# A change to a kernel

A Trainium2 kernel in Tile. Each change is traced through the code before it is run; then its result is given, and at the end why.

## The inputs

The reference program's inputs, by name, type and shape:

~~~text
L0_attn_x: float32 [4, 2048, 256]
L0_attn_Wq: float32 [256, 256]
L0_attn_Wk: float32 [256, 256]
L0_attn_Wv: float32 [256, 256]
L0_attn_Wb: float32 [16, 256]
L0_attn_Wo: float32 [256, 256]
L0_attn_conv_q: float32 [256, 4]
L0_attn_conv_k: float32 [256, 4]
L0_attn_conv_v: float32 [256, 4]
L0_attn_o_norm_w: float32 [16]
L0_ffn_gate_w: float32 [32, 256]
L0_ffn_gate_bias: float32 [32]
L0_ffn_expert_gate: float32 [32, 128, 256]
L0_ffn_expert_up: float32 [32, 128, 256]
L0_ffn_expert_down: float32 [32, 256, 128]
L0_ffn_shared_gate: float32 [256, 256]
L0_ffn_shared_up: float32 [256, 256]
L0_ffn_shared_down: float32 [256, 256]
L1_attn_A_log: float32 [16]
L1_attn_B: float32 [16, 256]
L1_attn_C: float32 [256, 16]
L1_attn_D: float32 [256]
L1_attn_W_delta: float32 [256, 256]
L1_attn_b_delta: float32 [256]
L1_ffn_weight: float32 [256, 256]
L1_ffn_bias: float32 [256]
~~~

## The kernel

This version passes the check below. Parts that the changes do not touch are left out, as marked.

~~~python
import itertools
from contextlib import ExitStack, nullcontext
import numpy as np
import concourse.bacc as bacc
import concourse.bass as bass
import concourse.tile as tile
from concourse import mybir
from concourse._compat import with_exitstack
from concourse.bass_utils import run_bass_kernel_spmd
from concourse.ap import dram_disjoint_views
from concourse.masks import make_identity
F32 = mybir.dt.float32
I32 = mybir.dt.int32
U32 = mybir.dt.uint32
AF = mybir.ActivationFunctionType
ALU = mybir.AluOpType
AX = mybir.AxisListType
PSUM = bass.MemoryType.PSUM
DRAM = bass.MemoryType.DRAM
P = 128
NB, SEQ, DM = 4, 2048, 256
NC2 = DM // P
NH, HD = 16, 16
T = 128
NBLK = SEQ // T
TOK = NB * T
C = 16
NF, NU = 2, 4
NK = NF * NU
HH = 4
NP = NH // 2
NE, NSH = 32, 2
NEX = NE + NSH
NG, GE = 4, NE // 4
NST = 16
TOPK = 8
NGRP = 2
GB = NBLK // NGRP
TR = 2 * P
REG = TOK * GB + TR
NTILE = TOK * GB * TOPK // TR + NE
NTC = -(-NTILE // P)
NROW = NE * REG + TR
XB = 2
AHEAD = 0.8
EB = 2
KC = 4
QB = 32
MAGIC = 1.5 * 2.0**20
class Shared:
    def __init__(self, ctx, tc, a):
        nc = tc.nc
        self.nc, self.tc, self.a = nc, tc, a
        self.const = ctx.enter_context(tc.tile_pool(name="const", bufs=1))
        self.dram = ctx.enter_context(tc.tile_pool(name="scratch", bufs=2, space=DRAM))
        self.ident = self.const.tile([P, P], F32, name="ident")
        make_identity(nc, self.ident)
        self.eps5 = self.fill("eps5", 1e-5)
    def fill(self, name, value, shape=(P, 1), pool=None):
        t = (pool or self.const).tile(list(shape), F32, name=name)
        self.nc.gpsimd.memset(t, value)
        return t
    def load(self, name, shape, src, pool=None):
        t = (pool or self.const).tile(shape, F32, name=name)
        self.nc.sync.dma_start(t, src)
        return t
def weave(main, *others):
    steps, points = main
    left = [[g, n, 0, start, share] for g, n, start, share in others]
    for j, _ in enumerate(steps):
        for l in left:
            g, n, done, start, share = l
            goal = n * ((j + 1) / points - start) / share
            while l[2] < goal and g is not None and l[2] < n:
                if next(g, l) is l:
                    l[0] = g = None
                    break
                l[2] += 1
    for l in left:
        if l[0] is not None:
            for _ in l[0]:
                pass
class Layer:
    def __init__(self, ctx, tc, sh, psum):
        pool = lambda name, bufs, **k: ctx.enter_context(tc.tile_pool(name=name, bufs=bufs, **k))
        self.sh, self.nc, self.psum = sh, tc.nc, psum
        self.work = pool("lwork", 2)
        self.small = pool("lsmall", 2)
    def layernorm(self, x):
        nc, small = self.nc, self.small
        st = small.tile([P, NB, 6], F32, name="st")
        mv = small.tile([P, NB, 2], F32, name="mv")
        for b in range(NB):
            nc.vector.bn_stats(st[:, b, :], x[:, b, :])
            nc.vector.bn_aggr(mv[:, b, :], st[:, b, :])
        yield
        rs = small.tile([P, NB], F32, name="rs")
        nc.scalar.activation(rs, mv[:, :, 1], AF.Sqrt, bias=self.sh.eps5)
        nc.vector.reciprocal(rs, rs)
        xn = self.work.tile([P, NB, DM], F32, name="xn", bufs=2)
        for b in range(NB):
            nc.vector.tensor_scalar(
                xn[:, b, :], x[:, b, :], mv[:, b, 0:1], rs[:, b : b + 1],
                op0=ALU.subtract, op1=ALU.mult,
            )
        yield
        return xn
    def transposed(self, xn):
        nc = self.nc
        xt = self.work.tile([P, NC2, TOK], F32, name="xt", bufs=2)
        for c in range(NC2):
            ps = self.psum.tile([P, TOK], F32, name="xps", tag="mm")
            for b in range(NB):
                nc.tensor.transpose(
                    ps[:, b * P : (b + 1) * P], xn[:, b, c * P : (c + 1) * P], self.sh.ident
                )
            nc.scalar.copy(xt[:, c, :], ps)
            yield
        return xt
def delta_layer(sh, nblk, layer, psum, done, others):
    nc, tc, a = sh.nc, sh.tc, sh.a
    with ExitStack() as ctx:
        pool = lambda name, bufs, **k: ctx.enter_context(tc.tile_pool(name=name, bufs=bufs, **k))
        const = pool("dconst", 1)
        work = pool("dwork", 2)
        small = pool("dsmall", 2)
        pst = pool("dstate", 1, space=PSUM)
        pc = pool("dchunk", 2, space=PSUM)
        def load(name, shape, src):
            return sh.load(name, shape, src, pool=const)
        def load_x(i):
            x = layer.work.tile([P, NB, DM], F32, name="x", bufs=XB)
            nc.sync.dma_start(x, a["x"].rearrange("b (n p) d -> n p b d", p=P)[i])
            return x
# ... lines 135 to 147 left out
        tm = [const.tile([P, 2, NP, NB, 2 * C], F32, name=f"tm{j}") for j in range(2)]
        for t in tm:
            nc.gpsimd.memset(t, 0.0)
        state = const.tile([P, 2, 2, NC2, P], F32, name="state")
        nc.vector.memset(state, 0.0)
        sps = [pst.tile([P, 2, NC2, P], F32, name=f"sps{h}") for h in range(2)]
        halo, keys, vals, qsq, betas, lanes, outer = {}, {}, {}, {}, {}, {}, {}
        def project(i):
            xn = yield from layer.layernorm(load_x(i))
            xt = yield from layer.transposed(xn)
            kq = work.tile([P, NK, NC2, NB, C, 2], F32, name="kq", bufs=2)
            vh = work.tile([P, NK, NC2, NB, C], F32, name="vh", bufs=2)
            new_halo = work.tile([P, 3, NC2, NB, KC - 1], F32, name="halo", bufs=2)
            rq = small.tile([P, NK, NH], F32, name="rq", bufs=2)
            def chunks(t):
                return t.rearrange("p b (k t) -> p k b t", t=C)
            def conv(w, c):
                ps = psum.tile([P, TOK], F32, name="proj", tag="mm")
# ... lines 166 to 170 left out
                pre = work.tile([P, NB, T + KC - 1], F32, name="pre")
                if i == 0:
                    nc.gpsimd.memset(pre[:, :, 0 : KC - 1], 0.0)
                else:
                    nc.gpsimd.tensor_copy(pre[:, :, 0 : KC - 1], halo[i - 1][:, w, c])
                nc.scalar.copy(pre[:, :, KC - 1 :], ps.rearrange("p (b t) -> p b t", b=NB))
                nc.gpsimd.tensor_copy(new_halo[:, w, c], pre[:, :, T:])
                y = work.tile([P, NB, T], F32, name="cy", tag="t2", bufs=3)
                nc.vector.tensor_scalar(
# ... lines 180 to 187 left out
            pb = psum.tile([NH, TOK], F32, name="pb", tag="mm")
# ... lines 189 to 192 left out
            bet = layer.work.tile([NH, NB, NU, NF, C], F32, name="bet", tag="hs", bufs=2)
# ... lines 194 to 199 left out
            bscr = sh.dram.tile([NB, NU, NP, 2, NF * C], F32, name="bscr")
# ... lines 201 to 207 left out
            for c in range(NC2):
# ... lines 209 to 212 left out
                sq = layer.work.tile([P, NK, NB, C, 2], F32, name="sq", tag="tmp4", bufs=1)
                nc.scalar.square(sq, kq[:, :, c])
                ps = psum.tile([P, NK, NB, C], F32, name="pss", tag="mm")
                nc.tensor.matmul(ps, same, sq[..., 0], start=True, stop=True)
                s = work.tile([P, NK, NB, C], F32, name="knorm", bufs=2)
                nc.scalar.activation(s, ps, AF.Sqrt, bias=eps6)
                norm.append(s)
                yield
                ps = psum.tile([P, NK, P // HD], F32, name="prq", tag="mm")
                for k in range(NK):
                    nc.tensor.matmul(
                        ps[:, k, :], sq[:, k].rearrange("p b t w -> p (b t w)"), hsel,
                        start=True, stop=True,
                    )
                nc.vector.tensor_scalar(
# ... lines 228 to 231 left out
            for c in range(NC2):
                y = conv(2, c)
                act = work.tile([P, NK, NB, C], F32, name="act", tag="t2", bufs=3)
# ... lines 235 to 240 left out
        def gram(i):
            kq = keys[i]
            gscr = sh.dram.tile([NB * C, NF, NU, NP, 2, 2 * C], F32, name="gscr")
            for f in range(NF):
                gk = work.tile([P, NU, NP, 2, 2 * C], F32, name="gk", bufs=1)
                pairs = gk.rearrange("p u (c h q) r t -> p h u c (q r t)", c=NC2, h=2)
                for u0 in range(0, NU, 2):
                    kqd = work.tile([P, 2 * NC2 * NB, HH, 2 * C], F32, name="kqd", bufs=1)
                    for h in range(HH):
                        nc.gpsimd.tensor_scalar(
                            kqd[:, :, h, :],
                            kq[:, f * NU + u0 : f * NU + u0 + 2].rearrange(
# ... lines 253 to 258 left out
                    pg = [
                        psum.tile([P, 2, NC2, HH * 2 * C], F32, name=f"pg{h}", tag="mm")
                        for h in range(2)
                    ]
                    for u in range(2):
                        for c in range(NC2):
                            for h in range(2):
                                rows = slice(h * 64, (h + 1) * 64)
                                for b in range(NB):
                                    nc.tensor.matmul(
                                        pg[h][b * 32 : (b + 1) * 32, u, c],
                                        kq[rows, f * NU + u0 + u, c, b].rearrange("p t w -> p (t w)"),
                                        cols[rows, u, c, b],
                                        start=True, stop=True,
                                    )
                    for h in range(2):
# ... lines 275 to 277 left out
            lq = work.tile([P, C * P + 2 * C], F32, name="lq", bufs=1)
# ... lines 279 to 284 left out
            bt = small.tile([P, 2, NF, C], F32, name="bt")
            nc.sync.dma_start(
                bt.rearrange("p r f t -> p (r f t)"),
                betas.pop(i).rearrange("b u q r m -> (b u q) (r m)"),
            )
            lanes[i] = lq, bt
            yield
        def substitute(i):
            lq, bt = lanes.pop(i)
            def main(t):
                return t[:, 0 : C * P].rearrange("p (j u t) -> p j u t", j=C, u=NU)
            def diagonal(t):
                v = t.rearrange("p (j s) -> p s j", s=P + 2)
                return v[:, 0 : P : 2 * C, :]
            e = work.tile([P, C * P + 2 * C], F32, name="e", bufs=1)
            nc.gpsimd.memset(e, 0.0)
            gam = small.tile([P, NU, C], F32, name="gam")
            nc.vector.tensor_scalar(gam, diagonal(lq), 1e-12, None, op0=ALU.max)
# ... lines 303 to 306 left out
            ng = small.tile([P, NU, C], F32, name="ng")
# ... lines 308 to 313 left out
            )
            lqv, ev = main(lq), main(e)
            yield
            for j in range(C):
                n, m = j + 1, 2 * C - (2 * j + 1)
                t = work.tile([P, n, NU, m], F32, name="step", tag="step", bufs=2)
                nc.vector.tensor_tensor(
                    t,
                    lqv[:, j : j + 1, :, 2 * j + 1 :].broadcast_to([P, n, NU, m]),
                    ev[:, 0:n, :, 2 * j : 2 * j + 1].broadcast_to([P, n, NU, m]),
                    op=ALU.mult,
                )
                nc.vector.tensor_tensor(
                    ev[:, 0:n, :, 2 * j + 1 :], ev[:, 0:n, :, 2 * j + 1 :], t, op=ALU.add
                )
                yield
            escr = sh.dram.tile([NF, C, 2, P, 2 * C], F32, name="escr")
            for f in range(NF):
                for r in range(2):
                    nc.sync.dma_start(
                        escr[f, :, r].rearrange("j l t -> l j t"), ev[:, :, f * 2 + r, :]
                    )
            outer[i] = escr.rearrange("f j r l t -> f (j r) (l t)")
        def load_t(i, g):
            t = tm[g % 2]
            f, u = g // 2, g % 2 * 2
            for b in range(NB):
                l = (b * 32 + u * NP) * 2 * C
                nc.sync.dma_start(
                    t[b * 32 : (b + 1) * 32, :, :, b].rearrange("j u p t -> j (u p) t"),
                    outer[i][f, :, l : l + 2 * NP * 2 * C].rearrange("j (l t) -> j l t", t=2 * C),
                )
        def chain():
            parts = {0: prepare(0, 0)}
            for i in range(nblk):
                ot = work.tile([P, NC2, NB, T], F32, name="ot", bufs=1)
                for k in range(NK):
                    n = i * NK + k + 1
                    if n < nblk * NK:
                        parts[n] = prepare(*divmod(n, NK))
                        yield
                    if k % NU == 0:
                        ro = work.tile([P, NU, DM], F32, name="ro", bufs=2)
                    finish(i, k, *parts.pop(n - 1), ro[:, k % NU, :])
                    yield
                    if k % NU == NU - 1:
                        normalise(k // NU, ro, qsq[i], ot)
                        yield
                output(i, ot)
                yield
        def prepare(i, k):
            if k % 2 == 0:
                load_t(i, k // 2)
            kq, vh = keys[i], vals[i]
            tmk = tm[k // 2 % 2][:, k % 2]
            twice = work.tile([P, 2, NC2, NB * C, 2], F32, name="twice", bufs=1)
            for w, src in ((0, vh[:, k]), (1, kq[:, k, :, :, :, 0])):
                nc.gpsimd.tensor_copy(
                    twice[:, w],
                    src.rearrange("p c b t -> p c (b t)")
                    .unsqueeze(3)
                    .broadcast_to([P, NC2, NB * C, 2]),
                )
            vk = psum.tile([P, 2, NC2, P], F32, name="vk", tag="mm")
            for w in range(2):
                for c in range(NC2):
                    nc.tensor.transpose(
                        vk[:, w, c, :], twice[:, w, c].rearrange("p n r -> p (n r)"), sh.ident
                    )
            vkm = work.tile([P, 2, NP, 2, HD], F32, name="vkm")
            pairs = vk.rearrange("p w c (q r d) -> p (w c q) r d", r=2, d=HD)
            for r in range(2):
                nc.scalar.activation(
                    vkm.rearrange("p w q r d -> p (w q) r d")[:, :, r, :], pairs[:, :, r, :],
                    AF.Copy, scale=parity[:, r : r + 1],
                )
            kr = work.tile([P, 2, DM], F32, name="kr")
            for h in range(2):
                nc.scalar.activation(
                    kr[:, h, :], vk[:, 1].rearrange("p c d -> p (c d)"),
                    AF.Copy, scale=kmask[:, h : h + 1],
                )
            c0 = pc.tile([P, 2, DM], F32, name="c0")
            for p in range(NP):
                nc.tensor.matmul(
                    c0[:, :, p * 32 : (p + 1) * 32], tmk[:, p].rearrange("p b t -> p (b t)"),
                    vkm[:, :, p].rearrange("p w r d -> p w (r d)"),
                    start=(p == 0), stop=False, skip_group_check=True,
                )
            wr = work.tile([P, DM], F32, name="wr", bufs=1)
            nc.scalar.copy(wr, c0[:, 1])
            wt = psum.tile([P, NC2, NB, C, 2], F32, name="wt", tag="mm")
            for c in range(NC2):
                nc.tensor.transpose(
                    wt[:, c].rearrange("p b t w -> p (b t w)"), wr[:, c * P : (c + 1) * P],
                    sh.ident,
                )
            wq = work.tile([P, NC2, NB, C, 2], F32, name="wq")
            nc.scalar.mul(wq[..., 0], wt[..., 0], -1.0)
            nc.vector.tensor_tensor(
                wq[..., 1], kq[:, k, :, :, :, 1], wt[..., 1], op=ALU.subtract
            )
            return c0, wq, kr
        def finish(i, k, c0, wq, kr, ro):
            for c in range(NC2):
                for b in range(NB):
                    nc.tensor.matmul(
                        c0[b * 32 : (b + 1) * 32, 0, c * P : (c + 1) * P],
                        wq[:, c, b].rearrange("p t w -> p (t w)"),
                        state[:, b // 2, b % 2, c, :],
                        start=False, stop=True, skip_group_check=True,
                    )
            nc.scalar.copy(ro, c0[:, 0])
            if i == nblk - 1 and k == NK - 1:
                return
            for h2 in range(2):
                for c in range(NC2):
                    for h in range(2):
                        rows = slice(h * 64, (h + 1) * 64)
                        nc.tensor.matmul(
                            sps[h][:, h2, c, :],
                            kr[rows, h2, c * P : (c + 1) * P], ro[rows, c * P : (c + 1) * P],
                            start=(i == 0 and k == 0 and h2 == 0 and c == 0), stop=True,
                            skip_group_check=True,
                        )
            for h in range(2):
# ... lines 440 to 444 left out
        def normalise(f, ro, rq, ot):
            sq = layer.work.tile([P, NU, DM], F32, name="osq", tag="tmp4", bufs=1)
            nc.scalar.square(sq, ro)
            ss = small.tile([P, NU, NH], F32, name="oss")
            nc.vector.tensor_reduce(
                ss.rearrange("p u h -> p (u h)"),
                sq.rearrange("p u (h d) -> p (u h) d", d=HD), axis=AX.X, op=ALU.add,
            )
            nc.vector.tensor_tensor(ss, ss, rq[:, f * NU : (f + 1) * NU, :], op=ALU.add)
            nc.scalar.activation(ss, ss, AF.Sqrt, scale=1.0 / HD)
            nc.vector.reciprocal(ss, ss)
            heads = ro.rearrange("p u (h d) -> p (u h) d", d=HD)
            nc.vector.tensor_tensor(
                heads, heads,
                ss.rearrange("p u h -> p (u h)").unsqueeze(2).broadcast_to([P, NU * NH, HD]),
                op=ALU.mult,
            )
            for c in range(NC2):
                po = psum.tile([P, NU, NB, C, 2], F32, name="po", tag="mm")
                for u in range(NU):
                    nc.tensor.transpose(
                        po[:, u].rearrange("p b t w -> p (b t w)"),
                        ro[:, u, c * P : (c + 1) * P], sh.ident,
                    )
                nc.scalar.copy(
                    ot[:, c, :, f * NU * C : (f + 1) * NU * C].rearrange(
                        "p b (u t) -> p u b t", u=NU
                    ),
                    po[..., 1],
                )
        def output(i, ot):
            x = load_x(i)
            for b0 in range(0, NB, 2):
                ps = psum.tile([P, 2, DM], F32, name="pso", tag="mm")
                for j in range(2):
                    for c in range(NC2):
                        nc.tensor.matmul(
                            ps[:, j, :], ot[:, c, b0 + j, :], wo[:, c, :],
                            start=(c == 0), stop=(c == NC2 - 1),
                        )
                nc.vector.tensor_tensor(
                    x[:, b0 : b0 + 2, :], x[:, b0 : b0 + 2, :], ps, op=ALU.add
                )
            done(i, x)
        def ahead(i):
            yield from project(i)
            yield from gram(i)
            yield from substitute(i)
        for _ in ahead(0):
            pass
        steps = chain()
        for i in range(nblk):
            points = 2 * NK + 3
            block = itertools.islice(steps, points)
            side = [(ahead(i + 1), 42, 0, AHEAD)] if i + 1 < nblk else []
            weave((block, points), *side, *others(i))
        for _ in steps:
            pass
class Router:
    def __init__(self, ctx, sh, layer, xs, rt):
        nc, a, small, psum = sh.nc, sh.a, layer.small, layer.psum
        const = ctx.enter_context(sh.tc.tile_pool(name="rconst", bufs=1))
        ident = sh.ident
        def load(name, shape, src):
            return sh.load(name, shape, src, pool=const)
        gatew = load("gatew", [P, NC2, NE], a["gatew"].rearrange("(c p) e -> p c e", p=P))
        gateb = load("gateb", [P, NE], a["gateb"].partition_broadcast(P))
        lower = load("lower", [P, NG, NG], a["lower"].partition_broadcast(P))
        first = load("first", [P, NE], a["first"])
        earlier = load("earlier", [P, P], a["earlier"])
        rowno = load("rowno", [P, 1], a["rowno"])
        tileno = load("tileno", [P, NTC], a["tileno"])
        wgs = load("wgs", [P, NSH, NC2, P], a["wgs"])
        wus = load("wus", [P, NSH, NC2, P], a["wus"])
        wds = load("wds", [P, NSH, DM], a["wds"])
        ones = sh.fill("ones", 1.0, (P, P), pool=const)
        zeros = sh.fill("zeros", 0.0, (P, DM), pool=const)
        state = {}
        def choose(xt):
            pl = psum.tile([P, NB, NE], F32, name="pl", tag="mm")
            for b in range(NB):
                for k in range(NC2):
                    nc.tensor.matmul(
                        pl[:, b, :], xt[:, k, b * P : (b + 1) * P], gatew[:, k, :],
                        start=(k == 0), stop=(k == NC2 - 1),
                    )
            score = small.tile([P, NB, NE], F32, name="score", bufs=1)
            nc.scalar.activation(score, pl, AF.Sigmoid)
            choice = small.tile([P, NB, NE], F32, name="choice", bufs=1)
            nc.vector.tensor_tensor(
                choice, score, gateb.unsqueeze(1).broadcast_to([P, NB, NE]), op=ALU.add
            )
            top = small.tile([P, NB * NG, 8], F32, name="top", bufs=1)
            grp = choice.rearrange("p b (g e) -> p (b g) e", g=NG)
            for j in range(NB * NG):
                nc.vector.max(top[:, j, :], grp[:, j, :])
            yield
            gs = small.tile([P, NB, NG], F32, name="gs")
            nc.vector.tensor_tensor(
                gs.rearrange("p b g -> p (b g)"), top[:, :, 0], top[:, :, 1], op=ALU.add
            )
            rival = gs.unsqueeze(2).broadcast_to([P, NB, NG, NG])
            own = gs.unsqueeze(3).broadcast_to([P, NB, NG, NG])
            gt = small.tile([P, NB, NG, NG], F32, name="gt", bufs=1)
            eq = small.tile([P, NB, NG, NG], F32, name="eq", bufs=1)
            nc.vector.tensor_tensor(gt, rival, own, op=ALU.is_gt)
            nc.vector.tensor_tensor(eq, rival, own, op=ALU.is_equal)
# ... lines 552 to 555 left out
            gm = small.tile([P, NB * NG], F32, name="gm")
# ... lines 557 to 560 left out
            masked = small.tile([P, NB, NE], F32, name="masked", bufs=1)
# ... lines 562 to 567 left out
            best = small.tile([P, NB, 8], F32, name="best")
            rest = small.tile([P, NB, NE], F32, name="rest", bufs=1)
# ... lines 570 to 576 left out
            chosen = small.tile([P, NB, NE], F32, name="chosen", bufs=1)
            nc.vector.tensor_tensor(chosen, rest, masked, op=ALU.not_equal)
            nc.vector.tensor_tensor(rest, chosen, score, op=ALU.mult)
            tot = small.tile([P, NB], F32, name="tot")
# ... lines 581 to 583 left out
            weight = small.tile([P, NB, NE], F32, name="weight", bufs=1)
# ... lines 585 to 591 left out
        def place(i, chosen, weight, count):
            pc = psum.tile([P, NE], F32, name="pc", tag="mm")
            pr = psum.tile([P, NB, NE], F32, name="pr", tag="mm")
            nc.tensor.matmul(pc, ident, count, start=True, stop=False)
            for b in range(NB):
                nc.tensor.matmul(pc, ones, chosen[:, b, :], start=False, stop=(b == NB - 1))
            nc.tensor.matmul(
                pr, ident, count.unsqueeze(1).broadcast_to([P, NB, NE]), start=True, stop=False
            )
            nc.tensor.matmul(pr, earlier, chosen, start=False, stop=False)
            for b in range(1, NB):
                nc.tensor.matmul(
                    pr[:, b:, :], ones, chosen[:, 0 : NB - b, :], start=False, stop=(b == NB - 1)
                )
            count = small.tile([P, NE], F32, name="count")
            nc.scalar.copy(count, pc)
            yield
            row = small.tile([P, NB, NE], F32, name="place", bufs=1)
# ... lines 610 to 613 left out
            mine = small.tile([P, NB, TOPK], F32, name="mine")
            for b in range(NB):
                nc.vector.max(mine[:, b, :], row[:, b, :])
            pick = layer.work.tile([P, NB, TOPK, NE], F32, name="pick", tag="tmp4", bufs=1)
# ... lines 618 to 627 left out
            )
            places = rt["place"][i // GB].rearrange("p (i b k) -> p i b k", b=NB, k=TOPK)
            nc.vector.tensor_scalar(places[:, i % GB], mine, -1.0, None, op0=ALU.add)
            rows = small.tile([P, NB, TOPK], U32, name="rows")
            nc.vector.tensor_copy(rows, places[:, i % GB])
            yield
            return count, rows
        def stage_route(i, x, count, views):
# ... lines 636 to 639 left out
            for b in range(NB):
                yield
                for k in range(TOPK):
                    nc.gpsimd.indirect_dma_start(
                        views[(i % GB * NB + b) * TOPK + k],
                        bass.IndirectOffsetOnAxis(ap=rows[:, b, k : k + 1], axis=0),
                        xn[:, b, :], None, bounds_check=NROW - 1,
                    )
            hs = []
            for e in range(NSH):
                pg = psum.tile([P, TOK], F32, name="pg", tag="mm")
                pu = psum.tile([P, TOK], F32, name="pu", tag="mm")
# ... lines 652 to 656 left out
                h = layer.work.tile([P, TOK], F32, name="hs", bufs=2)
                nc.scalar.activation(h, pg, AF.Silu)
                nc.vector.tensor_tensor(h, h, pu, op=ALU.mult)
                hs.append(h)
                yield
            for b0 in range(0, NB, 2):
                ps = psum.tile([P, 2, DM], F32, name="pss", tag="mm")
# ... lines 664 to 672 left out
        def route(i, x):
            g = i // GB
            if i % GB == 0:
                state["views"] = dram_disjoint_views(rt["rows"][g], GB * NB * TOPK + 2 * NE + 2)
                for h in range(2):
                    nc.sync.dma_start(
                        state["views"][-1 - h][NE * REG + h * P : NE * REG + (h + 1) * P, :], zeros
                    )
                state["count"] = small.tile([P, NE], F32, name="count")
                nc.vector.memset(state["count"], 0.0)
            state["count"] = yield from stage_route(i, x, state["count"], state["views"])
            if i % GB == GB - 1:
                yield from end_group(g, state["count"], state["views"])
        self.route = route
        def end_group(g, count, views):
            pad = small.tile([P, NE], F32, name="pad", bufs=1)
            nc.vector.scalar_tensor_tensor(pad, count, -1.0, first, op0=ALU.add, op1=ALU.add)
            nc.vector.tensor_scalar(pad, pad, rowno, None, op0=ALU.add)
            padi = small.tile([P, 2, NE], U32, name="padi", bufs=1)
            nc.vector.tensor_copy(padi[:, 0], pad)
            nc.vector.tensor_scalar(padi[:, 1], pad, float(P), None, op0=ALU.add)
            for e in range(NE):
                for h in range(2):
                    nc.gpsimd.indirect_dma_start(
                        views[GB * NB * TOPK + 2 * e + h],
                        bass.IndirectOffsetOnAxis(ap=padi[:, h, e : e + 1], axis=0),
                        zeros, None, bounds_check=NROW - 1,
                    )
            yield
            tiles = small.tile([P, NE], I32, name="tiles", bufs=1)
            nc.vector.tensor_scalar(tiles, count, float(TR - 1), None, op0=ALU.add)
            nc.vector.tensor_scalar(tiles, tiles, 8, None, op0=ALU.arith_shift_right)
            ntile = small.tile([P, NE], F32, name="ntile")
            nc.vector.tensor_copy(ntile, tiles)
            ends = small.tile([P, NE], F32, name="ends")
            nc.vector.tensor_tensor_scan(
                ends, ones[:, 0:NE], ntile, initial=0.0, op0=ALU.mult, op1=ALU.add
            )
            skip = small.tile([P, NE], F32, name="skip")
# ... lines 712 to 715 left out
            at = layer.work.tile([P, GB * NB * TOPK], F32, name="at", tag="hs", bufs=2)
            nc.vector.tensor_copy(at, mine)
            for e in range(1, NE):
                step = small.tile([P, GB * NB * TOPK], F32, name="step", bufs=1)
# ... lines 720 to 726 left out
            past = small.tile([P, NTC, NE], F32, name="past", bufs=1)
# ... lines 728 to 731 left out
            ex = small.tile([P, NTC], F32, name="ex")
# ... lines 733 to 736 left out
            r0 = small.tile([P, NTC], F32, name="r0")
# ... lines 738 to 740 left out
            nc.vector.scalar_tensor_tensor(r0, ex, float(REG), r0, op0=ALU.mult, op1=ALU.add)
            nc.vector.tensor_scalar(r0, r0, float(NE * REG), None, op0=ALU.min)
            nc.vector.tensor_scalar(ex, ex, float(NE - 1), None, op0=ALU.min)
            table = small.tile([P, 2, NTC], I32, name="table")
            nc.vector.tensor_copy(table[:, 0], ex)
            nc.vector.tensor_copy(table[:, 1], r0)
            nc.sync.dma_start(rt["table"][g].rearrange("w (c p) -> p w c", p=P), table)
class Experts:
    def __init__(self, ctx, sh, rt):
        tc = sh.tc
        pool = lambda name, bufs, **k: ctx.enter_context(tc.tile_pool(name=name, bufs=bufs, **k))
        self.sh, self.rt = sh, rt
        self.work = pool("ework", 2)
        self.psum = pool("epsum", 2, space=PSUM)
    def group(self, g):
        sh, rt, work, psum = self.sh, self.rt, self.work, self.psum
        nc, tc, ident = sh.nc, sh.tc, sh.ident
        def after(ins):
            return nullcontext() if ins is None else tc.issue_after(ins.ins)
        table = work.tile([1, 2, NTILE], I32, name="tablerow", bufs=1)
        nc.sync.dma_start(table, rt["table"][g][:, 0:NTILE].unsqueeze(0))
        last = None
        for t in range(NTILE):
# ... lines 764 to 766 left out
            w = work.tile([P, 6 * P], F32, name="we", bufs=EB)
            nc.sync.dma_start(w, sh.a["wexp"][bass.ds(e, 1)].rearrange("a p m -> p (a m)"))
            xg = work.tile([P, 2, DM], F32, name="xg", bufs=EB)
# ... lines 770 to 772 left out
            px = psum.tile([P, NC2, 2, P], F32, name="px", tag="ep")
# ... lines 774 to 776 left out
            xt = work.tile([P, NC2, TR], F32, name="xe")
            nc.scalar.copy(xt, px.rearrange("p c n t -> p c (n t)"))
            gu = psum.tile([P, 2, TR], F32, name="gu", tag="ep")
# ... lines 780 to 786 left out
            h = work.tile([P, TR], F32, name="he")
            nc.scalar.activation(h, gu[:, 0, :], AF.Silu)
            nc.vector.tensor_tensor(h, h, gu[:, 1, :], op=ALU.mult)
            py = psum.tile([P, 2, DM], F32, name="py", tag="ep")
            for n in range(2):
                nc.tensor.matmul(
                    py[:, n, :], h[:, n * P : (n + 1) * P], w[:, 4 * P :], start=True, stop=True
                )
            y = work.tile([P, 2, DM], F32, name="ye")
# ... lines 796 to 798 left out
def last_layers(ctx, sh, layer, xs, xout, rt):
    nc, tc, a = sh.nc, sh.tc, sh.a
    pool = lambda name, bufs, **k: ctx.enter_context(tc.tile_pool(name=name, bufs=bufs, **k))
# ... lines 802 to 808 left out
    def load(name, shape, src):
        return sh.load(name, shape, src, pool=const)
    def load_x(i):
        x = layer.work.tile([P, NB, DM], F32, name="x", bufs=XB)
        nc.sync.dma_start(x, xs[i])
        return x
    one = sh.fill("one", 1.0, pool=const)
    meanw = sh.fill("meanw", 1.0 / DM, (P, NST), pool=const)
    def load_y(i):
        ys = []
        places = rt["place"][i // GB].bitcast(U32)
        for b in range(NB):
            y = work.tile([P, TOPK, DM], F32, name="y", bufs=4)
            for k in range(TOPK):
                j = (i % GB * NB + b) * TOPK + k
                nc.gpsimd.indirect_dma_start(
                    y[:, k, :], None, rt["out"][i // GB].rearrange("t n p d -> (t n p) d"),
                    bass.IndirectOffsetOnAxis(ap=places[:, j : j + 1], axis=0),
                    bounds_check=NTILE * TR - 1,
                )
            ys.append(y)
        return ys
    def quantize(dst, src, nblk):
        n = nblk * QB
        def temp(name):
            return work.tile([P, n], F32, name=name, tag="t2", bufs=6)
        def blocks(t):
            return t.rearrange("p (g k) -> p g k", k=QB)
        sc = small.tile([P, nblk], F32, name="qsc")
        nc.vector.tensor_reduce(
            sc, blocks(src), axis=AX.X, op=ALU.max, apply_absolute_value=True
        )
        nc.vector.tensor_scalar(sc, sc, 1.0 / 7.5, 1e-30, op0=ALU.mult, op1=ALU.max)
        ri = small.tile([P, nblk], F32, name="qri")
        nc.vector.reciprocal(ri, sc)
        y = temp("qy")
        nc.vector.tensor_tensor(
            blocks(y), blocks(src), ri.unsqueeze(2).broadcast_to([P, nblk, QB]), op=ALU.mult
        )
        e = temp("qe")
# ... lines 849 to 860 left out
        nc.vector.tensor_tensor(
            blocks(dst), blocks(r), sc.unsqueeze(2).broadcast_to([P, nblk, QB]), op=ALU.mult
        )
    w1 = const.tile([P, NC2, DM], F32, name="w1")
    l1 = {}
    def prepare_second_layer():
# ... lines 867 to 872 left out
        diag = const.tile([P, NC2, P], F32, name="diag")
# ... lines 874 to 879 left out
        neg_a = const.tile([NST, 1], F32, name="neg_a")
# ... lines 881 to 883 left out
        hstate = const.tile([NST, NB], F32, name="hstate")
        nc.vector.memset(hstate, 0.0)
        l1["h"] = hstate
        for o in range(NC2):
            wraw = work.tile([P, DM], F32, name="wraw", tag="wraw", bufs=1)
            nc.sync.dma_start(wraw, a["w1"][o * P : (o + 1) * P, :])
            wq = work.tile([P, DM], F32, name="wq", tag="wq", bufs=1)
            quantize(wq, wraw, DM // QB)
            ps = psum.tile([P, NC2, P], F32, name="wps", tag="mm")
# ... lines 893 to 895 left out
    def stage_sum(i):
        x, ys = load_x(i), load_y(i)
        x_of[i] = x
        for b in range(NB):
            for k in range(TOPK):
                nc.vector.scalar_tensor_tensor(
                    x[:, b, :], ys[b][:, k, :], rt["weight"][:, i, b, k : k + 1], x[:, b, :],
                    op0=ALU.mult, op1=ALU.add,
                )
            yield
    def stage_scan(i):
# ... lines 907 to 909 left out
        pd = psum.tile([NST, TOK], F32, name="pd", tag="mm")
        for c in range(NC2):
            pz = psum.tile([P, TOK], F32, name="pz", tag="mm")
# ... lines 913 to 918 left out
            zp = work.tile([P, TOK], F32, name="zp", tag="t2", bufs=6)
            nc.vector.tensor_scalar(zp, pz, bias, 0.0, op0=ALU.add, op1=ALU.max)
            zl = work.tile([P, TOK], F32, name="zl", tag="t2", bufs=6)
            nc.scalar.activation(zl, pz, AF.Abs, bias=bias)
            nc.scalar.activation(zl, zl, AF.Exp, scale=-1.0)
            nc.scalar.activation(zl, zl, AF.Ln, bias=one)
            nc.tensor.matmul(pd, meanw, zp, start=(c == 0), stop=False)
            nc.tensor.matmul(pd, meanw, zl, start=False, stop=(c == NC2 - 1))
            yield
        pbx = psum.tile([NST, TOK], F32, name="pbx", tag="mm")
# ... lines 929 to 932 left out
        da = small.tile([NST, TOK], F32, name="da", tag="row", bufs=3)
        nc.scalar.activation(da, pd, AF.Exp, scale=l1["neg_a"])
        bx = small.tile([NST, TOK], F32, name="bx", tag="row", bufs=3)
        nc.scalar.copy(bx, pbx)
        nc.vector.tensor_tensor(bx, bx, pd, op=ALU.mult)
        hs = small.tile([NST, TOK], F32, name="hs", tag="row", bufs=3)
# ... lines 939 to 948 left out
        for b0 in range(0, NB, 2):
            ps = psum.tile([P, 2, DM], F32, name="psy", tag="mm")
            for j in range(2):
                cols = slice((b0 + j) * T, (b0 + j + 1) * T)
                nc.tensor.matmul(ps[:, j, :], hs[:, cols], l1["ct"], start=True, stop=False)
                for c in range(NC2):
                    nc.tensor.matmul(
                        ps[:, j, c * P : (c + 1) * P], xt[:, c, cols], l1["diag"][:, c, :],
                        start=False, stop=(c == NC2 - 1),
                    )
            nc.vector.tensor_tensor(x[:, b0 : b0 + 2, :], x[:, b0 : b0 + 2, :], ps, op=ALU.add)
    def stage_ffn(i):
        x = x_of[i]
        xn = yield from layer.layernorm(x)
        flat = xn.rearrange("p b d -> p (b d)")
        half = NB * DM // 2
        for s in range(2):
            cols = flat[:, s * half : (s + 1) * half]
            quantize(cols, cols, half // QB)
            yield
        xt = yield from layer.transposed(xn)
        for b0 in range(0, NB, 2):
            ps = psum.tile([P, 2, DM], F32, name="psf", tag="mm")
            for j in range(2):
                cols = slice((b0 + j) * T, (b0 + j + 1) * T)
                for c in range(NC2):
                    nc.tensor.matmul(
                        ps[:, j, :], xt[:, c, cols], w1[:, c, :], start=(c == 0), stop=False
                    )
                nc.tensor.matmul(ps[:, j, :], ones, l1["bias"], start=False, stop=True)
            nc.vector.tensor_tensor(x[:, b0 : b0 + 2, :], x[:, b0 : b0 + 2, :], ps, op=ALU.add)
        nc.sync.dma_start(xout[i], x)
        del x_of[i]
    prepare_second_layer()
    def block(i):
        yield from stage_sum(i)
        yield from stage_scan(i)
        yield from stage_ffn(i)
    return block
@with_exitstack
def block_kernel(ctx: ExitStack, tc: tile.TileContext, a: dict, out: bass.AP):
    nblk = a.get("nblk", NBLK)
    sh = Shared(ctx, tc, a)
    keep = ctx.enter_context(tc.tile_pool(name="keep", bufs=1, space=DRAM))
    xs = [keep.tile([P, NB, DM], F32, name=f"xs{i}") for i in range(nblk)]
    rt = {
        "rows": [tc.nc.dram_tensor(f"rows{g}", (NROW, DM), F32).ap() for g in range(NGRP)],
        "out": [keep.tile([NTILE, 2, P, DM], F32, name=f"outs{g}") for g in range(NGRP)],
        "table": [keep.tile([2, NTC * P], I32, name=f"table{g}") for g in range(NGRP)],
        "place": [
            sh.const.tile([P, GB * NB * TOPK], F32, name=f"place{g}") for g in range(NGRP)
        ],
        "weight": sh.const.tile([P, nblk, NB, TOPK], F32, name="weightof"),
    }
    with tc.block(schedule_with_timeline_sim=True):
        psum = ctx.enter_context(tc.tile_pool(name="psum", bufs=2, space=PSUM))
        layer = Layer(ctx, tc, sh, psum)
        experts = Experts(ctx, sh, rt)
        tiles = {g: experts.group(g) for g in range(NGRP)}
        with ExitStack() as part:
            router = Router(part, sh, layer, xs, rt)
            ready = {}
            def others(i):
                out = []
                if i - 1 in ready:
                    out.append((router.route(i - 1, ready.pop(i - 1)), 24, 0, 0.6))
                if i > GB:
                    out.append((tiles[0], NTILE * (i - GB) / (NBLK - GB - 1), 0, 1))
                return out
            delta_layer(sh, nblk, layer, psum, ready.__setitem__, others)
            for _ in router.route(nblk - 1, ready.pop(nblk - 1)):
                pass
        with ExitStack() as part:
            for _ in tiles[0]:
                pass
            block = last_layers(part, sh, layer, xs, out.rearrange("b (n p) d -> n p b d", p=P), rt)
            for i in range(nblk):
                if i < GB:
                    weave((block(i), 22), (tiles[1], NTILE // GB, 0, 1))
                else:
                    for _ in block(i):
                        pass
def _layout(v):
    def c(x):
        return np.ascontiguousarray(x)
    def up(w, n):
        return w.reshape(n, P, NC2, P).transpose(3, 0, 2, 1)
    r = np.arange(P)
    same = (r[:, None] // HD == r[None, :] // HD).astype(np.float32)
    hsel = (r[:, None] // HD == np.arange(P // HD)[None, :]).astype(np.float32)
    parity = (r[:, None] % 2 == np.arange(2)[None, :]).astype(np.float32)
    kmask = ((r[:, None] // 32 % 2 == np.arange(2)[None, :]) & (r[:, None] % 2 == 0)).astype(
        np.float32
    )
    return {
        "x": c(v["L0_attn_x"]),
        "wqkv": c(np.stack([v["L0_attn_Wq"].T, v["L0_attn_Wk"].T, v["L0_attn_Wv"].T], axis=1)),
        "convw": c(np.stack([v["L0_attn_conv_q"], v["L0_attn_conv_k"], v["L0_attn_conv_v"]])),
        "wb": c(v["L0_attn_Wb"].T),
        "same": same,
        "hsel": hsel,
        "hmask": (r[:, None] // HD % HH == np.arange(HH)[None, :]).astype(np.float32),
        "parity": parity,
        "kmask": kmask,
        "wo": c(v["L0_attn_Wo"].T),
        "onw": c(np.tile(v["L0_attn_o_norm_w"], P // HD).reshape(P, 1)),
        "gatew": c(v["L0_ffn_gate_w"].T),
        "gateb": c(v["L0_ffn_gate_bias"]),
        "lower": c(np.tril(np.ones((NG, NG), np.float32), -1)),
        "wexp": c(
            np.concatenate(
                [
                    up(v["L0_ffn_expert_gate"], NE).transpose(1, 0, 2, 3).reshape(NE, P, DM),
                    up(v["L0_ffn_expert_up"], NE).transpose(1, 0, 2, 3).reshape(NE, P, DM),
                    v["L0_ffn_expert_down"].transpose(0, 2, 1),
                ],
                axis=2,
            )
        ),
        "wgs": c(up(v["L0_ffn_shared_gate"], NSH)),
        "wus": c(up(v["L0_ffn_shared_up"], NSH)),
        "wds": c(v["L0_ffn_shared_down"].reshape(DM, NSH, P).transpose(2, 1, 0)),
        "earlier": np.triu(np.ones((P, P), np.float32), 1),
        "first": c(np.tile(np.arange(NE, dtype=np.float32) * REG + 1, (P, 1))),
        "tileno": c(np.arange(P * NTC, dtype=np.float32).reshape(NTC, P).T),
        "rowno": c(np.arange(P, dtype=np.float32).reshape(P, 1)),
        "wdel": c(v["L1_attn_W_delta"].T),
        "bdel": c(v["L1_attn_b_delta"].reshape(NC2, P).T),
        "bt": c(v["L1_attn_B"].T),
        "ct": c(v["L1_attn_C"].T),
# ... lines 1079 to 1083 left out
def kernel(**inputs):
    arrays = _layout({k: np.asarray(x) for k, x in inputs.items()})
    nc = bacc.Bacc("TRN2", target_bir_lowering=False, num_devices=1)
    args = {
        name: nc.dram_tensor(
# ... lines 1089 to 1092 left out
    out = nc.dram_tensor("out_x", (NB, SEQ, DM), F32, kind="ExternalOutput").ap()
# ... lines 1094 to 1098 left out
~~~

## The check

Each version is built for the chip and then run in the instruction-level simulator with its race detector on. The run must end, and the outputs must be finite and agree with the reference within bounds. A version can fail by a data race, a semaphore race, a deadlock, NaN or inf, wrong values, a read of memory that it has not written, or a refusal by the build. The simulator fills memory that was never written with NaN and refuses most reads of bytes that still belong to an earlier tile. Tile gives a tile its slot at its first write; tiles of one tag take their slots in the order in which the code first writes them, while other ready work may be reordered; a deadlock over slots is found when the kernel is built.

## Change 1, to the kernel above

~~~diff
--- before.py
+++ after.py
@@ -64,21 +64,17 @@
         t = (pool or self.const).tile(shape, F32, name=name)
         self.nc.sync.dma_start(t, src)
         return t
-def weave(main, *others):
-    steps, points = main
-    left = [[g, n, 0, start, share] for g, n, start, share in others]
-    for j, _ in enumerate(steps):
-        for l in left:
-            g, n, done, start, share = l
-            goal = n * ((j + 1) / points - start) / share
-            while l[2] < goal and g is not None and l[2] < n:
-                if next(g, l) is l:
-                    l[0] = g = None
-                    break
-                l[2] += 1
-    for l in left:
-        if l[0] is not None:
-            for _ in l[0]:
+def weave(main, points, others):
+    others = [[*o, 0] for o in others]
+    for j, _ in enumerate(main):
+        for o in others:
+            stage, n, share, _, done = o
+            while o[4] < min(n, n * (j + 1) / points / share):
+                next(stage, None)
+                o[4] += 1
+    for stage, _, _, whole, _ in others:
+        if whole:
+            for _ in stage:
                 pass
 class Layer:
     def __init__(self, ctx, tc, sh, psum):
@@ -496,8 +492,8 @@
         for i in range(nblk):
             points = 2 * NK + 3
             block = itertools.islice(steps, points)
-            side = [(ahead(i + 1), 42, 0, AHEAD)] if i + 1 < nblk else []
-            weave((block, points), *side, *others(i))
+            side = [(ahead(i + 1), 42, AHEAD, True)] if i + 1 < nblk else []
+            weave(block, points, side + others(i))
         for _ in steps:
             pass
 class Router:
@@ -1011,9 +1007,9 @@
             def others(i):
                 out = []
                 if i - 1 in ready:
-                    out.append((router.route(i - 1, ready.pop(i - 1)), 24, 0, 0.6))
+                    out.append((router.route(i - 1, ready.pop(i - 1)), 24, 0.6, True))
                 if i > GB:
-                    out.append((tiles[0], NTILE * (i - GB) / (NBLK - GB - 1), 0, 1))
+                    out.append((tiles[0], NTILE / (NBLK - GB - 1), 1, False))
                 return out
             delta_layer(sh, nblk, layer, psum, ready.__setitem__, others)
             for _ in router.route(nblk - 1, ready.pop(nblk - 1)):
@@ -1024,7 +1020,7 @@
             block = last_layers(part, sh, layer, xs, out.rearrange("b (n p) d -> n p b d", p=P), rt)
             for i in range(nblk):
                 if i < GB:
-                    weave((block(i), 22), (tiles[1], NTILE // GB, 0, 1))
+                    weave(block(i), 22, [(tiles[1], NTILE / GB, 1, False)])
                 else:
                     for _ in block(i):
                         pass
~~~

### Trace

1. The diff, hunk by hunk.
- Hunk 1 rewrites `weave`: entries become `(stage, n, share, whole)` plus a counter; the final drain runs only where `whole` is true. No buffer is touched directly; the trace order changes.
- Hunk 2: `ahead(i + 1)` with n = 42, share 0.8, whole True.
- Hunk 3: `route` with 24, 0.6, True; `tiles[0]` with n = NTILE/7 and whole False.
- Hunk 4: `tiles[1]` with n = NTILE/GB and whole False. Touches the order of `rt["out"][1]` writes against `load_y` reads, and the tags `we`, `xg`, `ep`, `xe`, `he`, `ye`.

2. Constants. TOK = 512, GB = 8, TR = 256, NTILE = 512·8·8/256 + 32 = 128 + 32 = 160. NBLK − GB − 1 = 7. `nblk` is 16 by default; the builder call in `kernel` is left out.

3. The new loop. `others = [[*o, 0] for o in others]` gives five fields; the unpacking `stage, n, share, _, done = o` takes five, and it rebinds `_`, which is harmless. The drain `for stage, _, _, whole, _ in others` also takes five. `next(stage, None)` on a finished generator returns None and the counter still rises, so the while loop ends. All three call sites pass the new signature.

4. `ahead` and `route`. Old goal: n·((j+1)/points)/share, capped by n. New goal: min(n, n·(j+1)/points/share). These are the same up to float rounding. For ahead, points = 19: 42·(j+1)/15.2; for route: 24·(j+1)/11.4 = 40(j+1)/19. Can rounding change a step? Only where the goal is an exact integer: 42(j+1)/15.2 = 105(j+1)/38 is not an integer for j+1 ≤ 15; 40(j+1)/19 is not for j+1 ≤ 11; beyond that the cap holds. Both are drained by whole = True. The trace order of these two is unchanged, and list order side + others is kept.

5. `tiles[0]` in the old code. At i = 9, n = 160/7 = 22.9, so 23 steps were interleaved, then the final loop drained every remaining generator, tiles[0] included. So the old trace put 23 tiles among block 9 and 137 after it; blocks 10 to 15 found it exhausted.

6. `tiles[0]` in the new code. Each i from 9 to 15 steps until the counter reaches 22.86, that is 23 steps, provided the islice gives all 19 points. Chain yields per block: 8 prepare + 8 finish + 2 normalise + 1 output = 19; the last block lacks one prepare, 18 yields, so j+1 ends at 18 and the goal is 22.86·18/19 = 21.65, 22 steps. Total 6·23 + 22 = 160. Any remainder is drained by `for _ in tiles[0]: pass` before `last_layers`. Is group 0's table written before the first step? `route(7)` with `end_group(0)` runs in `others(8)`, whole True, so it is traced fully before i = 9, as before. `rt["out"][0]` is complete before `load_y(0)`.

7. Do interleaved experts conflict with routing of group 1? `route(8..15)` writes `rt["rows"][1]`, `rt["place"][1]`, `rt["table"][1]`; group 0 reads index 0 of `rt["rows"]` and `rt["table"]`. Its pools `ework` and `epsum` belong to `Experts` alone. `tablerow` has bufs=1: group 0's copy lives until its last tile, and group 1's is first written only after the drain of tiles[0]. PSUM: psum 2, epsum 2, dstate 2, dchunk 2 banks, all open together in both versions; no pool or tag size changes. `tc.issue_after` in `group` orders against `last`, an earlier instruction of the same generator as far as printed; the lines using it are left out.

8. `tiles[1]` in the old code. At i = 0, 20 steps were interleaved with `block(0)`, then the final loop drained the other 140. All of `rt["out"][1]` was traced before block 1.

9. `tiles[1]` in the new code. n = 20.0, points = 22, whole False, and no drain of tiles[1] follows anywhere. The counter reaches 20 only if `block(i)` yields at least 22 times; the goal after the last yield Y is 20·Y/22. Printed yields: `stage_sum` 4 (one per b). `stage_ffn`: layernorm 2, quantize 2, transposed 2, so 6. `stage_scan`: 2 in the c loop; it uses `xt`, and lines 907 to 909 are left out, as are 929 to 932 and 939 to 948. Printed total: 12. If `xt` comes from layernorm and transposed, which the use of `xt[:, c, cols]` suggests, 4 more give 16. Reaching 21 or 22 needs five or six further yields in about 14 unprinted lines; a scan loop over NB could add 4, giving 20.

10. Counting steps per block: Y = 16 gives goal 14.5, 15 steps, 120 in total; Y = 20 gives 18.2, 19 steps, 152; Y = 21 gives 19.09, 20 steps, 160; Y ≥ 22 gives 160. So Y ≥ 21 is required. The yield in `group` is left out (796 to 798); with 160 steps and one yield per tile, the store must also precede the yield for tile 159 to be stored. The constant 22 was only a pacing figure in the old code, since the drain covered any shortfall; likewise 42 and 24 are estimates backed by drains. It does not prove Y = 22.

11. Consequence of a shortfall. Tiles t ≥ 120 (or ≥ 152) of `outs1` are never traced. How many tiles are used? Sum of ceil(count/256) over 32 experts with 32768 rows in total: at least 128, and about 128 + 16 = 144 for counts with spread remainders. With 120 traced, rows of tiles 120 to about 143 are gathered by `load_y(8..15)` from unwritten DRAM. With 152 traced, the used tiles would probably be covered.

12. How it shows. The gather in `load_y` names the whole `rt["out"][1]` and reads rows by index within `bounds_check`. The simulator fills unwritten memory with NaN; here `outs1` holds no earlier tile's bytes. `x += y·weight` in `stage_sum` carries NaN into x for those tokens, and on to the output of blocks 8 to 15. Whether the read is refused as unwritten before the NaN surfaces, the Trainium skill does not say; the tile has been partly written, and the indices are data dependent.

13. Weighing. No race or slot cycle arises: Tile orders the traced accesses, and the expert pools are private. The one fault is the missing drain of tiles[1]. The printed lines show 12 yields, 16 with the evident normalisation and transpose, against the 21 needed for full cover and about 19 (18 steps, 144 tiles) for the likely used range. The forecast is that expert tiles of group 1 go untraced, their rows in `outs1` are gathered unwritten, and NaN reaches the output; a refusal as an unwritten read ranks second, a pass third.

Verdict before the run: it produces NaN or inf (chance of passing: 30 in 100).

### Result

The version produced NaN or inf.

~~~text
NonfiniteError: outs1_86 has 16384 nan elements, 50% of the runs that the gather moves
~~~

## Trying a fix

Steps 9 to 12 found this: the missing drain of `tiles[1]`. `outs1_86` is `rt["out"][1]`; 16384 elements are 64 rows of `DM` = 256, half of a 128-row `load_y` gather. Every group 1 tile needs tracing before `load_y(8)`; `whole` in block `GB - 1` keeps the even pacing.

~~~diff
--- before.py
+++ after.py
@@ -1021,5 +1021,5 @@
             for i in range(nblk):
                 if i < GB:
-                    weave(block(i), 22, [(tiles[1], NTILE / GB, 1, False)])
+                    weave(block(i), 22, [(tiles[1], NTILE / GB, 1, i == GB - 1)])
                 else:
                     for _ in block(i):
~~~

Blocks 0 to 7 still share the tiles, and the drain after block 7 runs the generator to its end, so all 160 tiles are written before the first gather from `outs1`. No pool, tag or space total changes, and tiles 0 to 159 keep their order. The remaining risk is a slot cycle or a register limit that only the added tail shows; the original drained a longer tail after block 0, so this weighs little. Chance of passing: 93 in 100.

The patched version passed the check.

The pass confirms that the missing drain of `tiles[1]` was the fault, and the patch cures it; the patched version was not run on a chip. "Every group 1 tile needs tracing" is slightly too strong. Which tiles hold routed rows is known only at run time, so every tile that the routing can fill must be traced, but 32768 rows over 32 experts fill at most 159 of the 160. "Keeps the even pacing" holds for blocks 0 to 6; block 7 also takes whatever they left. No interleaving needed for correctness is lost, and `tiles[0]` already has its own drain.

## Why change 1 failed

The rule comes from the code: Tile builds only what the generators trace, and the new `weave` drains an entry only `if whole`. The old `weave` drained every entry, which protected the passing kernel whatever the pacing figure 22 was. A chip would be harmed too (not run): the instructions are absent from the program, so `stage_sum` would add whatever those DRAM rows held.

The trace in hindsight. Step 9 decided it: no drain of `tiles[1]` follows. Step 8, "20 steps were interleaved with `block(0)`" and "the other 140", is false: 20 needs 21 yields, and with one yield per tile the NaN shows that there are fewer; with 16 it is 15 and 145. Step 9, "only if `block(i)` yields at least 22 times", is false: 21 suffices (19.09 gives 20 steps), as step 10 corrected. Step 9's "about 14 unprinted lines" also missed lines 913 to 918 in the `c` loop of `stage_scan`, where a yield would count twice. Steps 9 to 11 rested on left-out lines of `stage_scan` and `group` and on a guessed 144 used tiles; the result shows that used tiles went untraced, but not the yield count, and the pass of the patched version adds nothing on that count. Step 3's "All three call sites" is a miscount: the diff shows two calls of `weave`, one in `delta_layer` and one in `block_kernel`, and both pass the new signature. The result settles step 12's doubt: the read is reported as NaN, at the gather from `outs1`, before the output.

To carry over. When an interleaving helper stops draining its side generators unconditionally, find for each generator the lines that trace every result that can be read, before the code that reads it. A pacing constant such as `points` is not a count of yields; count them.
